# A change to a kernel

A Trainium2 kernel in raw Bass. Each change is traced through the code before it is run; then its result is given, and at the end why.

## The inputs

From the reference program:

~~~python
kernel_name = 'mk_xattn_ffn_d1_seqx_r4_8e2e26'
~~~

The reference program's inputs, by name, type and shape:

~~~text
x: float32 [4, 512, 256]
ctx_768: float32 [4, 512, 192]
L0_xattn_Wq: float32 [256, 256]
L0_xattn_bq: float32 [256]
L0_xattn_Wk: float32 [192, 256]
L0_xattn_bk: float32 [256]
L0_xattn_Wv: float32 [192, 256]
L0_xattn_bv: float32 [256]
L0_ffn_Wr: float32 [8, 256]
L0_ffn_W1: float32 [8, 1024, 256]
L0_ffn_b1: float32 [8, 1024]
L0_ffn_W2: float32 [8, 256, 1024]
L0_ffn_b2: float32 [8, 256]
~~~

## The kernel

This version passes the check below. Parts that the changes do not touch are left out, as marked.

~~~python
import math
from contextlib import ExitStack
import concourse.bass as bass
from concourse import mybir
F32 = mybir.dt.float32
F16 = mybir.dt.float16
BF16 = mybir.dt.bfloat16
I32 = mybir.dt.int32
ALU = mybir.AluOpType
ACT = mybir.ActivationFunctionType
AX = mybir.AxisListType
P = 128
B, LQ, D = 4, 512, 256
LK, TXT = 512, 192
E, M = 8, 1024
EPS = 1e-5
LEAST = -3e38
SCALE = float(D) ** -0.5
QT = LQ // P
KT = LK // P
NT = B * QT
DC = D // P
MC = M // P
TXT2 = TXT - P
FEAT = TXT + 1
PART = [P, FEAT - P]
N = NT * P
META = 4
ROW = D + META
TR = 2 * P
REGION = TR + N
UNITS = 2 * E
RING = 4
STAGE = list(range(RING + 1)) + [(u - RING - 1) % RING for u in range(RING + 1, UNITS)]
XBUF = 3
WARM2 = 5
WARM3 = 6
MQ = MC // 4
FIRST_E = E - 1
MINI = -(-((B - 2) * LQ - FIRST_E * (P - 1)) // P)
EARLY = -(-(2 * (B - 1) * LQ - MINI * P - E * (TR - 1)) // TR)
BLOCKS = (2 * N - MINI * P - EARLY * TR + E * (P - 1)) // P
SINGLES = E - 1
PAIRS = (BLOCKS - SINGLES) // 2
LATE = PAIRS + SINGLES
SLOTS = EARLY + LATE + MINI
# ... lines 47 to 53 stand in the diff
    singles = list(range(EARLY + PAIRS, EARLY + LATE))
    alone = EARLY + PAIRS - SINGLES - 1
    first = list(range(EARLY + LATE, SLOTS))
    return first + pairs[:alone] + [s for both in zip(pairs[alone:-1], singles) for s in both] + pairs[-1:]
TILES = expert_tiles()
NTILES = len(TILES)
LAST = NTILES - 1
def is_pair(t):
    return TILES[t] < EARLY + PAIRS
def halves(t):
    return 2 if is_pair(t) else 1
def width(t):
    return P * halves(t)
def chunks(t):
    return MQ * 2 // halves(t)
def groups(t):
    return MC // chunks(t)
BEFORE = [sum(halves(k) for k in range(t)) for t in range(NTILES + 1)]
GROUPS = [sum(groups(k) for k in range(t)) for t in range(NTILES + 1)]
def projection_order():
    def steps(name, b, count):
        return [(name, b, k) for k in range(count)]
    order = steps("a", 0, DC) + steps("qb", 0, 1)
    b = 0
    order += steps("v", 0, KT)[0:1] + steps("xt", 0, 2) + steps("v", 0, KT)[1:3] + steps("q", 0, 2)
    order += steps("v", 0, KT)[3:4] + steps("sum", 0, 1) + steps("xt", b + 1, 2) + steps("q", b + 1, 2)
    order += steps("sum", 1, 1) + steps("v", b + 1, KT)[0:2] + steps("v", b + 1, KT)[2:4]
    for b in range(1, B - 1):
        order += steps("x2t", b - 1, 2) + steps("sum", 2 * b, 1) + steps("logits", b - 1, 1) + steps("xt", b + 1, 2)
        order += steps("q", b + 1, 2) + steps("rank", b - 1, 1) + steps("sum", 2 * b + 1, 1) + steps("v", b + 1, KT)[0:2]
        order += steps("v", b + 1, KT)[2:4]
    b = B - 1
    order += steps("x2t", b - 1, 2) + steps("sum", 2 * b, 1) + steps("logits", b - 1, 1) + steps("rank", b - 1, 1)
    order += steps("sum", 2 * b + 1, 1) + steps("x2t", b, 2) + steps("logits", b, 1) + steps("rank", b, 1)
    return {use: n for n, use in enumerate(order)}
def taken_by_vector(use):
    return use[0] in ("rank", "sum", "qb") or use[0:2] == ("v", 0)
def build(nc, x, ctxT, WqT, bq, WkT, WvB, WrT, W1T, b1, W2T, b2, rows, out):
    uses = projection_order()
    with ExitStack() as ctx:
        def psum(name, shape, dt=F32):
            return ctx.enter_context(nc.psum_tensor(name, shape, dt))
        def sem(name):
            return ctx.enter_context(nc.semaphore(name))
# ... lines 98 to 104 left out
        before = sb("before", [P, P], BF16)
# ... lines 106 to 132 left out
        nextrow = sb("nextrow", [P, B + 1, E])
# ... lines 134 to 154 left out
        send = [sb(f"send{k}", [P, QT, ROW]) for k in range(2)]
# ... lines 156 to 168 left out
        place = sb("place", [P, B, 2, QT], I32)
        xm = sb("xm", [P, MB, 2, META])
# ... lines 171 to 212 left out
        o_ps = [psum(f"o_ps{i}", [P, 512]) for i in range(2)]
        h_ps = [s_ps[0], s_ps[1], t_ps[0], t_ps[1]]
        y_ps = o_ps
        wqk_in = sem("wqk_in")
        wv_in = sem("wv_in")
        ones_row = sem("ones_row")
        wr_in = sem("wr_in")
        b_in = sem("b_in")
        x_in = [sem(f"x_in{i}") for i in range(XBUF)]
        ctx_in = [sem(f"ctx_in{i}") for i in range(2)]
        b2_in = sem("b2_in")
        prep = sem("prep")
        busy_set = sem("busy_set")
        consts = sem("consts")
        qb_ready = sem("qb_ready")
        b1q_ready = sem("b1q_ready")
        proj_full = sem("proj_full")
        proj_free = [sem(f"proj_free{i}") for i in range(2)]
        stats1_ready = sem("stats1_ready")
        stats2_ready = sem("stats2_ready")
        ln_var = sem("ln_var")
        ln_rstd = sem("ln_rstd")
        xn_ready = sem("xn_ready")
        ln2_var = sem("ln2_var")
        ln2_rstd = sem("ln2_rstd")
        xn2_ready = sem("xn2_ready")
        s_full = sem("s_full")
        max_ready = sem("max_ready")
        p_ready = sem("p_ready")
        t_full = sem("t_full")
        pt_ready = sem("pt_ready")
        inv_ready = sem("inv_ready")
        o_full = sem("o_full")
        x2_ready = sem("x2_ready")
        gap_ready = sem("gap_ready")
        ratio_ready = sem("ratio_ready")
        row_split = sem("row_split")
        pads_set = sem("pads_set")
        chosen_ready = sem("chosen_ready")
        gate_ready = sem("gate_ready")
        sent = [sem(f"sent{i}") for i in range(2)]
        staged_in = [sem(f"staged_in{i}") for i in range(RING + 1)]
        squared = sem("squared")
        scale_ready = sem("scale_ready")
        down_ready = sem("down_ready")
        high_ready = sem("high_ready")
        low_ready = sem("low_ready")
        chain = sem("chain")
        tables_ready = sem("tables_ready")
        spare_set = sem("spare_set")
        stored = sem("stored")
        added = sem("added")
        xt_in = [sem(f"xt_in{i}") for i in range(XB)]
        meta_in = [sem(f"meta_in{i}") for i in range(MB)]
        h_full = sem("h_full")
        g_ready = sem("g_ready")
        gs_ready = sem("gs_ready")
        y_full = sem("y_full")
        y_ready = sem("y_ready")
        g_high = sem("g_high")
        y_biased = sem("y_biased")
        gated = sem("gated")
        warmed = sem("warmed")
        def bank_of(*use):
            return proj[uses[use] % 2]
        def unit_tiles(u):
            e = u // 2
            return (w1h[:, e, :], w1l[:, e, :]) if u % 2 == 0 else (w2h[:, e, :], w2l[:, e, :])
        def rows_in(t):
            return 16 * (t // XB + 1)
        def metas_in(t):
            return 16 * (t // MB + 1)
        def split_of(t, m):
            return GROUPS[t] + m // chunks(t) + 1
        block = ctx.enter_context(nc.Block())
        @block.sync
        def _(sp):
            def load_unit(u):
                earlier = [k for k in range(u) if STAGE[k] == STAGE[u]]
                if earlier:
                    sp.wait_ge(low_ready, earlier[-1] + 1)
                src = W1T[u // 2] if u % 2 == 0 else W2T[u // 2]
                c = DC if u % 2 == 0 else MC
                sp.dma_start(stages[STAGE[u]].rearrange("p (c n) -> p c n", c=c),
                             src.rearrange("(c p) n -> p c n", p=P)).then_inc(staged_in[STAGE[u]], 16)
            def load_ctx(b):
                if b >= 2:
                    sp.wait_ge(s_full, QT * (b - 1))
                sp.dma_start(ctx_sb[b % 2][:, 0, :], ctxT[b, 0:P, :]).then_inc(ctx_in[b % 2], 16)
                sp.dma_start(ctx_sb[b % 2][0:TXT2, 1, :], ctxT[b, P:TXT, :]).then_inc(ctx_in[b % 2], 16)
            def load_x(b):
                if b >= XBUF:
                    sp.wait_ge(xn2_ready, b - XBUF + 1)
                    sp.wait_ge(stored, 16 * (b - XBUF + 1))
                sp.dma_start(x_sb[b % XBUF], x[b].rearrange("(t p) d -> p t d", p=P)).then_inc(x_in[b % XBUF], 16)
            load_x(0)
            sp.dma_start(wqT_sb[:, :, 0:D], WqT.rearrange("(c p) n -> p c n", p=P)).then_inc(wqk_in, 16)
            sp.dma_start(wkT_sb[:, :, 0:FEAT], WkT.rearrange("(c p) n -> p c n", p=P)).then_inc(wqk_in, 16)
            load_ctx(0)
            sp.dma_start(wv_sb[:, 0, :], WvB[0:P, :]).then_inc(wv_in, 16)
            sp.dma_start(wv_sb[0:FEAT - P, 1, :], WvB[P:FEAT, :]).then_inc(wv_in, 16)
            load_unit(0)
            load_unit(1)
            load_x(1)
            sp.dma_start(wr_sb[:], WrT.rearrange("(c p) n -> p c n", p=P)).then_inc(wr_in, 16)
            load_unit(2)
            load_unit(3)
            load_ctx(1)
            load_unit(4)
            sp.wait_ge(proj_full, uses["qb", 0, 0] + 1)
            load_x(2)
            for u in range(5, UNITS):
                load_unit(u)
                if u == 6:
                    load_ctx(2)
                if u == 8:
                    load_x(3)
                if u == 10:
                    load_ctx(3)
            def load_rows(t):
                if t >= XB:
                    sp.wait_ge(h_full, GROUPS[t - XB + 1])
                if t >= MB:
                    sp.wait_ge(added, 16 * BEFORE[t - MB + 1])
                slot, wide = TILES[t], width(t)
                first = sp.value_load(row_of[0:1, slot:slot + 1], min_val=0, max_val=E * REGION - wide)
                sp.dma_start_transpose(xT[:, t % XB, :, 0:wide],
                                       rows[bass.ds(first, wide), 0:D].bitcast(F16)).then_inc(xt_in[t % XB], 16)
                sp.dma_start(xm[:, t % MB, 0:halves(t), :],
                             rows[bass.ds(first, wide), D:ROW].rearrange("(h p) d -> p h d", p=P)).then_inc(meta_in[t % MB], 16)
            sp.wait_ge(tables_ready, 1)
            sp.wait_ge(pads_set, 16 * E)
            for i in range(2):
                sp.wait_ge(sent[i], 16 * QT * 2)
# ... lines 347 to 357 stand in the diff
                sp.wait_ge(sent[i], 16 * QT * 4)
            for t in range(FIRST_LATE, NTILES):
                load_rows(t)
            sp.wait_ge(spare_set, 16)
            sp.wait_ge(stored, 16 * B)
            sp.wait_ge(added, 16 * BEFORE[NTILES])
        @block.gpsimd
        def _(pool):
            nc.gpsimd.memset(busy[:], 1.0).then_inc(busy_set, 1)
            nc.gpsimd.memset(ident[:], 0.0).then_inc(prep, 1)
            nc.gpsimd.memset(ones[:], 1.0).then_inc(prep, 1)
            nc.gpsimd.memset(send[0][:], 0.0).then_inc(prep, 1)
            nc.gpsimd.memset(ones32[:], 1.0)
            nc.gpsimd.memset(half[:], -0.5)
            nc.gpsimd.memset(euler[:], math.e)
            nc.gpsimd.memset(none[:], 0.0)
            nc.gpsimd.memset(again[:], 0.0)
            nc.gpsimd.memset(sq[:], 0.0)
            nc.gpsimd.memset(warm[:], 0.0)
            nc.gpsimd.memset(slot_min[:, PAIRS:LATE], float(PAIRS))
            nc.gpsimd.memset(slot_wide[:, 0:PAIRS], float(TR))
            nc.gpsimd.memset(slot_wide[:, PAIRS:LATE], float(P))
            exact = dict(allow_small_or_imprecise_dtypes=True)
            nc.gpsimd.iota(spare[:], pattern=[[P, 2]], base=N, channel_multiplier=1).then_inc(prep, 1)
            pool.wait_ge(prep, 4)
            nc.gpsimd.tensor_copy(send[0][:, 0:2, ROW - 1:ROW].bitcast(I32),
                                  spare[:].unsqueeze(2)).then_inc(prep, 1)
            nc.gpsimd.affine_select(out=ident[:], in_=ident[:], compare_op=ALU.not_equal, fill=1.0, base=0,
                                    pattern=[[-1, P]], channel_multiplier=1)
            nc.gpsimd.affine_select(out=before[:], in_=ones[:], compare_op=ALU.is_gt, fill=0.0, base=0,
                                    pattern=[[1, P]], channel_multiplier=-1)
            nc.gpsimd.iota(rank8[:], pattern=[[0, QT], [-1, E]], base=E, channel_multiplier=0, **exact)
            nc.gpsimd.iota(token[:], pattern=[[P, NT]], base=0, channel_multiplier=1)
            nc.gpsimd.iota(slot_no[:], pattern=[[1, EARLY]], base=0, channel_multiplier=0, **exact)
            nc.gpsimd.iota(slot_row[:], pattern=[[TR, EARLY]], base=0, channel_multiplier=0, **exact)
            nc.gpsimd.iota(slot_min[:, 0:PAIRS], pattern=[[1, PAIRS]], base=0, channel_multiplier=0, **exact)
            nc.gpsimd.iota(slot_add[:], pattern=[[1, LATE]], base=0, channel_multiplier=0, **exact)
            nc.gpsimd.iota(expert_no[:], pattern=[[1, E]], base=0, channel_multiplier=0, **exact)
            nc.gpsimd.iota(seg_no[:], pattern=[[1, SEG]], base=0, channel_multiplier=0, **exact)
            nc.gpsimd.iota(lane[:], pattern=[[P, 2]], base=0, channel_multiplier=1, **exact)
            nc.gpsimd.iota(base[:], pattern=[[REGION, E]], base=TR, channel_multiplier=0, **exact).then_inc(consts, 1)
            pool.wait_ge(consts, 1)
            def rsqrt(which, b, var, done):
                pool.wait_ge(var, b + 1)
                nc.gpsimd.tensor_tensor(rstd[:, which, b * QT:(b + 1) * QT], vare[:, which, b * QT:(b + 1) * QT],
                                        half[:, b * QT:(b + 1) * QT], ALU.pow).then_inc(done, 1)
# ... lines 404 to 413 stand in the diff
            for b in range(B):
                last = b == B - 1
                if not last:
                    rsqrt(0, b + 1, ln_var, ln_rstd)
                if not b:
                    pool.wait_ge(prep, 5)
                    for e in range(E):
                        pool.dma_start(rows[e * REGION:e * REGION + TR, :].rearrange("(h p) d -> p h d", p=P),
                                       send[0][:, 0:2, :]).then_inc(pads_set, 16)
                    pool.dma_start(out[N:N + TR, :].rearrange("(h p) d -> p h d", p=P),
# ... lines 424 to 435 stand in the diff
                    if r == 0:
                        pool.wait_ge(added, 16 * (BEFORE[t] + r))
                    pool.indirect_dma_start(out=out, out_offset=bass.IndirectOffsetOnAxis(
                                                ap=xm[:, t % MB, r, META - 1:META].bitcast(I32), axis=0),
                                            in_=y2[:, t % 2, r, :], in_offset=None, compute_op=ALU.add).then_inc(added, 16)
            second_over_first(B - 1)
# ... lines 442 to 450 stand in the diff
                scatter(t)
        @block.tensor
        def _(pe):
            pe.wait_ge(busy_set, 1)
            for k in range(WARM):
                nc.tensor.matmul(o_ps[0][:], busy[:, 0:P], busy[:], start=True, stop=True)
            def begin(use):
                n = uses[use]
                if n >= 2:
                    pe.wait_ge(proj_free[n % 2], n // 2)
                return proj[n % 2]
            def taken(use):
                pe.wait_ge(proj_free[uses[use] % 2], uses[use] // 2 + 1)
            def fold():
                pe.wait_ge(wqk_in, 32)
                for c in range(DC):
                    bank = begin(("a", 0, c))
                    for k in range(DC):
                        i = nc.tensor.matmul(bank[:, 0:FEAT], wqT_sb[:, k, c * P:(c + 1) * P], wkT_sb[:, k, 0:FEAT],
                                             start=(k == 0), stop=(k == DC - 1))
                    i.then_inc(proj_full, 1)
                pe.wait_ge(b_in, 32)
                bank = begin(("qb", 0, 0))
                for c in range(2):
                    for k in range(DC):
                        i = nc.tensor.matmul(bank[0:PART[c], c:c + 1], wkT_sb[:, k, c * P:c * P + PART[c]], bq_sb[:, k:k + 1],
                                             start=(k == 0), stop=(k == DC - 1))
                i.then_inc(proj_full, 1)
            def values(b, chunks=range(KT)):
                if b == 0:
                    pe.wait_ge(wv_in, 32)
                    pe.wait_ge(ones_row, 2)
                pe.wait_ge(ctx_in[b % 2], 32 * (b // 2 + 1))
                for k in chunks:
                    bank = begin(("v", b, k))
                    for t in range(2):
                        i = nc.tensor.matmul(bank[:, 0:D], ctx_sb[b % 2][0:PART[t], t, k * P:(k + 1) * P],
# ... lines 488 to 552 left out
            def ranks(b):
                bank = begin(("rank", b, 0))
                pe.wait_ge(chosen_ready, b + 1)
                m = chosen[:].rearrange("p q e -> p (q e)")
                n = QT * E
                nc.tensor.matmul(bank[:, 0:n], before[:], m, start=True, stop=False, skip_group_check=True)
                for k in range(1, QT):
                    nc.tensor.matmul(bank[:, k * E:n], ones[:], m[:, 0:n - k * E], start=False, stop=False,
                                     skip_group_check=True)
                for k in range(QT):
                    i = nc.tensor.matmul(bank[:, n:n + E], ones[:], m[:, k * E:(k + 1) * E], start=False,
                                         stop=(k == QT - 1), skip_group_check=True)
                i.then_inc(proj_full, 1)
# ... lines 566 to 602 left out
            for b in range(1, B - 1):
# ... lines 604 to 619 left out
                ranks(b - 1)
# ... lines 621 to 655 left out
            def expert(t):
                slot = TILES[t]
                if t == 0:
                    pe.wait_ge(tables_ready, 1)
                if t == MINI:
                    pe.wait_ge(tables_ready, 2)
                return pe.value_load(expert_of[0:1, slot:slot + 1], min_val=0, max_val=E - 1)
            def firsts(t, e, s):
                if t == 0:
                    pe.wait_ge(low_ready, 2 * FIRST_E - 1)
                if t == MINI:
                    pe.wait_ge(low_ready, UNITS - 1)
                for piece in range(2 * s * chunks(t), 2 * (s + 1) * chunks(t)):
                    hidden(t, e, piece)
            def seconds(t, e, r, s):
                if t == 0:
                    pe.wait_ge(low_ready, 2 * FIRST_E)
                if t == MINI:
                    pe.wait_ge(low_ready, UNITS)
                for m in range(s * chunks(t), (s + 1) * chunks(t)):
                    second(t, e, r, m)
            b = B - 1
            scores(b, 0)
            scores(b, 1)
            turn_normal(b - 1)
            add_all(2 * b)
            scores(b, 2)
            turn_probs(b, 0)
            logits(b - 1)
            turn_probs(b, 1)
            scores(b, 3)
            attend(b, 0)
            turn_probs(b, 2)
            attend(b, 1)
            ranks(b - 1)
            add_all(2 * b + 1)
            turn_probs(b, 3)
            attend(b, 2)
            attend(b, 3)
            e0 = expert(0)
            firsts(0, e0, 0)
# ... lines 697 to 704 stand in the diff
            seconds(1, e1, 0, 1)
            e2 = expert(2)
            logits(b)
            firsts(2, e2, 0)
# ... lines 709 to 715 stand in the diff
                    pe.wait_ge(tables_ready, 3)
# ... lines 717 to 737 stand in the diff
            act.dma_start(b1_sb[:], b1).then_inc(b_in, 16)
            def take(use, out_ap, in_ap, bias=None, scale=1.0):
                n = uses[use]
                if taken_by_vector(use):
                    return
                act.wait_ge(proj_full, n + 1)
                if bias is None:
                    nc.scalar.activation(out_ap, in_ap, ACT.Copy, scale=scale).then_inc(proj_free[n % 2], 1)
                else:
                    nc.scalar.activation(out_ap, in_ap, ACT.Identity, bias=bias, scale=scale).then_inc(proj_free[n % 2], 1)
            def soft(b, q):
                n = QT * b + q
                act.wait_ge(max_ready, n + 1)
                if n >= 2:
                    act.wait_ge(t_full, n - 1)
                nc.scalar.activation(probs[:, n % 2, :], s_ps[n % 2][:, 0:LK], ACT.Exp, bias=negmax[:, n:n + 1],
                                     accum_out=rowsum[:, n:n + 1]).then_inc(p_ready, 1)
            def take_turned(b, q):
                n = QT * b + q
                act.wait_ge(t_full, n + 1)
                if n >= 2:
                    act.wait_ge(o_full, n - 1)
                nc.scalar.activation(probsT[:, n % 2, :, :].rearrange("p a b -> p (a b)"), t_ps[n % 2][:],
                                     ACT.Copy).then_inc(pt_ready, 1)
            def square(u):
                if u == UNITS - 1:
                    act.wait_ge(xn_ready, B)
                    act.wait_ge(proj_full, uses["xt", B - 1, 1] + 1)
                if u == 0:
                    act.wait_ge(consts, 1)
                act.wait_ge(staged_in[STAGE[u]], 16 * STAGE[0:u + 1].count(STAGE[u]))
                nc.scalar.activation(unit_tiles(u)[u < UNITS - 1].bitcast(BF16), stages[STAGE[u]], ACT.Square,
                                     accum_out=sq[:, u, 0:1]).then_inc(squared, 1)
            def high(u):
                if u == UNITS - 2:
                    act.wait_ge(stored, 16 * (B - 1))
                act.wait_ge(scale_ready, u // 2 + 1)
# ... lines 775 to 829 left out
            for b in range(1, B - 1):
# ... lines 831 to 859 left out
            def expert(t):
                slot = TILES[t]
                if t == 0:
                    act.wait_ge(down_ready, 1)
                    act.wait_ge(tables_ready, 1)
                if t == MINI:
                    act.wait_ge(tables_ready, 2)
# ... lines 867 to 880 left out
            b = B - 1
# ... lines 882 to 899 left out
            e1 = expert(1)
# ... lines 901 to 903 left out
            gelu(1, 0, e1)
            store(b)
            gelu(1, 1, e1)
            turned_rows("x2t", b)
            take_logits(b)
            for t in range(MINI, NTILES):
                if t == FIRST_LATE:
                    act.wait_ge(tables_ready, 3)
                e = expert(t)
                for s in range(groups(t)):
                    gelu(t, s, e)
        @block.vector
        def _(dve):
# ... lines 917 to 946 left out
                nc.vector.tensor_copy(v_sb[:, k, :], proj[n % 2][:, 0:D]).then_inc(proj_free[n % 2], 1)
            def aggregate(which, b):
                dve.wait_ge((stats1_ready, stats2_ready)[which], QT * (b + 1))
                for q in range(QT):
                    i = nc.vector.bn_aggr(mv[:, which, QT * b + q, :], stats[:, which, QT * b + q, :])
                mark("moments", i)
            def add_eps(which, b):
                after("moments")
                tiles = slice(QT * b, QT * (b + 1))
                nc.vector.tensor_scalar(vare[:, which, tiles], mv[:, which, tiles, 1], EPS, None,
                                        ALU.add).then_inc((ln_var, ln2_var)[which], 1)
            def normal(which, b, q, dst, src):
                n = QT * b + q
                return nc.vector.tensor_scalar(dst, src, mv[:, which, n, 0:1], rstd[:, which, n:n + 1],
                                               ALU.subtract, ALU.mult)
            def ln1_moment(b, q):
                if q == 0:
                    dve.wait_ge(x_in[b % XBUF], 16 * (b // XBUF + 1))
                nc.vector.bn_stats(stats[:, 0, QT * b + q, :], x_sb[b % XBUF][:, q, :]).then_inc(stats1_ready, 1)
            def ln1_apply(b, q):
                if q == 0:
                    dve.wait_ge(ln_rstd, b + 1)
                    if b:
                        dve.wait_ge(proj_full, uses["xt", b - 1, 1] + 1)
                i = normal(0, b, q, xn[:, q, :], x_sb[b % XBUF][:, q, :])
                if q == QT - 1:
                    i.then_inc(xn_ready, 1)
            def ln2_apply(b):
                dve.wait_ge(ln2_rstd, b + 1)
                if b:
                    dve.wait_ge(proj_full, uses["x2t", b - 1, 1] + 1)
                    dve.wait_ge(row_split, 2 * b)
                for q in range(QT):
                    i = normal(1, b, q, xn2[:, q, :], x_sb[b % XBUF][:, q, :])
                i.then_inc(xn2_ready, 1)
            def halves_of(b):
                return (send[b % 2][:, :, k * (D // 2):(k + 1) * (D // 2)].bitcast(F16) for k in range(2))
            def rows_high(b):
                dve.wait_ge(xn2_ready, b + 1)
                if b >= 2:
                    dve.wait_ge(sent[b % 2], 32 * QT * (b // 2))
                if b == 0:
                    dve.wait_ge(pads_set, 16 * E)
                    dve.wait_ge(spare_set, 16)
                high, rest = halves_of(b)
                nc.vector.tensor_copy(high, xn2[:]).then_inc(row_split, 1)
            def rows_low(b):
                dve.wait_ge(row_split, 2 * b + 1)
                high, rest = halves_of(b)
                nc.vector.tensor_tensor(rest, xn2[:], high, ALU.subtract).then_inc(row_split, 1)
            def row_max(b, q):
                n = QT * b + q
                dve.wait_ge(s_full, n + 1)
                nc.vector.tensor_reduce(negmax[:, n:n + 1], s_ps[n % 2][:, 0:LK], AX.X, ALU.max,
                                        negate=True).then_inc(max_ready, 1)
            def invert(b, q):
                n = QT * b + q
                dve.wait_ge(p_ready, n + 1)
                nc.vector.reciprocal(rowinv[:, n:n + 1], rowsum[:, n:n + 1]).then_inc(inv_ready, 1)
            def residual(b, q):
                n = QT * b + q
                dve.wait_ge(inv_ready, n + 1)
                dve.wait_ge(o_full, n + 1)
                nc.vector.scalar_tensor_tensor(out=x_sb[b % XBUF][:, q, :], in0=o_ps[n % 2][:, 0:D], scalar=rowinv[:, n:n + 1],
                                               in1=x_sb[b % XBUF][:, q, :], op0=ALU.mult, op1=ALU.add).then_inc(x2_ready, 1)
            def ln2_moment(b, q):
                n = QT * b + q
                dve.wait_ge(x2_ready, n + 1)
                nc.vector.bn_stats(stats[:, 1, n, :], x_sb[b % XBUF][:, q, :]).then_inc(stats2_ready, 1)
            def scale_bounds(e):
                n = uses["sum", e, 0]
                both = slice(2 * e, 2 * e + 2)
                sums = proj[n % 2][:, 0:2]
                dve.wait_ge(proj_full, n + 1)
                if e == 0:
                    mark("b1_sum", nc.vector.tensor_copy(b1_sum[:], proj[n % 2][:, 2:2 + UNITS]))
                nc.vector.tensor_scalar(bound[:, both, 0], sums, 2.0, 2.0 ** -100, ALU.mult, ALU.max)
                after("b1_sum")
                nc.vector.scalar_tensor_tensor(out=bound[:, both, 1], in0=sums, scalar=4.0 * D,
                                               in1=b1_sum[:, both], op0=ALU.mult, op1=ALU.add).then_inc(proj_free[n % 2], 1)
            def scale_power(e):
# ... lines 1028 to 1055 left out
            def extra(b):
                return send[b % 2][:, :, D:ROW]
# ... lines 1058 to 1116 left out
            def gate_second(b):
                after("gate_first")
                nc.vector.tensor_tensor(extra(b)[:, :, 1], ratio[:], extra(b)[:, :, 0], ALU.mult)
            def place_next(b):
                n = uses["rank", b, 0]
                bank = proj[n % 2]
                dve.wait_ge(proj_full, n + 1)
                ahead = nextrow[:, b, :].unsqueeze(1).to_broadcast([P, QT, E])
                mark("next_at", nc.vector.tensor_tensor(next_at[:], bank[:, 0:QT * E].rearrange("p (q e) -> p q e", e=E),
                                                        ahead, ALU.add))
                nc.vector.tensor_tensor(nextrow[:, b + 1, :], bank[:, QT * E:QT * E + E], nextrow[:, b, :],
                                        ALU.add).then_inc(proj_free[n % 2], 1)
            def place_picks(b):
                after("next_at")
                nc.vector.tensor_tensor(place_of[:, 0], next_at[:], first_one, ALU.mult)
                mark("place_of", nc.vector.tensor_tensor(place_of[:, 1], next_at[:], second_one, ALU.mult))
            def place_sums(b):
                after("place_of")
                nc.vector.tensor_reduce(place[:, b, :, :], place_of[:], AX.X, ALU.max).then_inc(gate_ready, 1)
# ... lines 1136 to 1144 left out
            def first_have():
                counted(B - 3)
                mark("have", nc.vector.tensor_tensor(have[:, first], nextrow[:, B - 2, first], base[:, first], ALU.subtract))
# ... lines 1148 to 1158 left out
            def first_begin():
                after("last_whole")
                nc.vector.tensor_tensor(early_hot[:, 0:MINI, first], per_slot(slot_no[:, 0:MINI], MINI, FIRST_E),
                                        per_part(last_whole[:, first], MINI, FIRST_E), ALU.is_ge)
                mark("first_whole", nc.vector.tensor_tensor(first_whole[:, first], last_whole[:, first], whole_f[:, first],
                                                            ALU.subtract))
            def first_expert():
                after("first_whole")
                nc.vector.tensor_scalar(left[:, first], first_whole[:, first], -1.0, float(MINI), ALU.mult, ALU.add)
                nc.vector.scalar_tensor_tensor(out=start_row[:, first], in0=first_whole[:, first], scalar=-float(P),
                                               in1=base[:, first], op0=ALU.mult, op1=ALU.add)
                mark("early_expert", nc.vector.tensor_reduce(early_expert[:, 0:MINI], early_hot[:, 0:MINI, first], AX.X, ALU.add))
            def first_hot():
# ... lines 1172 to 1174 left out
                nc.vector.tensor_copy(expert_of[:, first_slots], early_expert[:, 0:MINI])
                nc.vector.tensor_scalar(rank_of[:, first_slots], early_expert[:, 0:MINI], -1.0, float(E), ALU.mult, ALU.add)
                mark("early_hot", nc.vector.tensor_tensor(early_hot[:, 0:MINI, first],
                                                          per_slot(early_expert[:, 0:MINI], MINI, FIRST_E),
                                                          per_part(expert_no[:, first], MINI, FIRST_E), ALU.is_equal))
            def first_rows():
# ... lines 1181 to 1183 left out
                mark("early_row", nc.vector.tensor_tensor(early_row[:, 0:MINI, first], early_hot[:, 0:MINI, first],
                                                          per_part(start_row[:, first], MINI, FIRST_E), ALU.mult))
            def first_at_row():
                after("early_row")
                mark("early_at", nc.vector.tensor_reduce(early_at[:, 0:MINI], early_row[:, 0:MINI, first], AX.X, ALU.add))
            def first_done():
                after("early_at")
                nc.vector.scalar_tensor_tensor(out=row_of[:, first_slots], in0=slot_no[:, 0:MINI], scalar=float(P),
                                               in1=early_at[:, 0:MINI], op0=ALU.mult, op1=ALU.add).then_inc(tables_ready, 1)
            def early_have():
                counted(B - 2)
                after("early_row")
                mark("have", nc.vector.tensor_tensor(have[:], nextrow[:, B - 1, :], rest2[:], ALU.subtract))
# ... lines 1197 to 1229 left out
            def early_done():
                after("early_at")
                nc.vector.tensor_tensor(row_of[:, 0:EARLY], early_at[:], slot_row[:], ALU.add).then_inc(tables_ready, 1)
            def late_table():
                end = nextrow[:, B, :]
# ... lines 1235 to 1255 left out
            def late_rows():
                end = nextrow[:, B, :]
# ... lines 1258 to 1272 left out
                nc.vector.tensor_copy(row_of[:, EARLY:EARLY + LATE], late_start[:]).then_inc(tables_ready, 1)
# ... lines 1274 to 1326 left out
            for b in range(1, B - 1):
# ... lines 1328 to 1374 left out
                place_next(b - 1)
                scale_bounds(2 * b + 1)
                gate_second(b - 1)
                place_picks(b - 1)
                invert(b, 3)
                place_sums(b - 1)
# ... lines 1381 to 1391 left out
            def split(t, s, e):
                if t == 0:
                    dve.wait_ge(low_ready, 2 * FIRST_E)
                dve.wait_ge(g_ready, GROUPS[t] + s + 1)
                m, n = slice(s * chunks(t), (s + 1) * chunks(t)), slice(0, width(t))
                by = up[:, bass.ds(e * 2, 1), 1:2].rearrange("p a n -> p (a n)").bitcast(F32)
                nc.vector.tensor_scalar(gh[:, t % 2, m, n], g[:, m, n], by, None, ALU.mult).then_inc(g_high, 1)
                dve.wait_ge(g_high, GROUPS[t] + s + 1)
                nc.vector.scalar_tensor_tensor(out=gl[:, t % 2, m, n], in0=g[:, m, n], scalar=by, in1=gh[:, t % 2, m, n],
                                               op0=ALU.mult, op1=ALU.subtract).then_inc(gs_ready, 1)
            def gate(t):
                dve.wait_ge(meta_in[t % MB], metas_in(t))
                slot, n = TILES[t], slice(0, halves(t))
                rank = rank_of[:, slot:slot + 1]
                first, second, choice = (xm[:, t % MB, n, c] for c in range(3))
# ... lines 1407 to 1429 left out
            def expert(t):
                slot = TILES[t]
                if t == 0:
                    dve.wait_ge(tables_ready, 1)
                if t == MINI:
                    dve.wait_ge(tables_ready, 2)
                return dve.value_load(expert_of[0:1, slot:slot + 1], min_val=0, max_val=E - 1)
            b = B - 1
# ... lines 1438 to 1479 left out
            place_next(b - 1)
            gate_second(b - 1)
            place_picks(b - 1)
            scale_bounds(2 * b + 1)
            place_sums(b - 1)
# ... lines 1485 to 1501 left out
            early_hots()
            low(u + 1, 0)
            ln2_moment(b, 3)
            early_rows()
            aggregate(1, b)
            early_ats()
            e0 = expert(0)
            low(u + 1, 1)
            add_eps(1, b)
            low(u + 2, 0)
            split(0, 0, e0)
            split(0, 1, e0)
            e1 = expert(1)
            early_done()
            ln2_apply(b)
            low(u + 2, 1)
            split(1, 0, e1)
            split(1, 1, e1)
            rows_high(b)
            low(u + 3, 0)
            low(u + 3, 1)
            gate(0)
            route_top(b)
            rows_low(b)
            route_less(b)
            result(0, 0, e0)
            route_first_at(b)
            route_first8(b)
            route_first_one(b)
            route_others(b)
            route_gap(b)
            e2 = expert(2)
            route_second_at(b)
            route_second_rank(b)
            route_second8(b)
            route_second_one(b)
            split(2, 0, e2)
            route_chosen(b)
# ... lines 1540 to 1553 stand in the diff
                    result(t - 1, halves(t - 1) - 1, before)
                if t + 1 == FIRST_LATE:
                    dve.wait_ge(tables_ready, 3)
                then = expert(t + 1)
                for s in range(groups(t + 1)):
                    split(t + 1, s, then)
                gate(t)
                if is_pair(t):
                    result(t, 0, now)
                if t == MINI:
                    late_table()
                if t == MINI + 1:
                    late_rows()
                before, now = now, then
            result(LAST - 2, halves(LAST - 2) - 1, before)
# ... lines 1569 to 1577 stand in the diff
            result(LAST, 1, then)
def kernel(x, ctx_768, L0_xattn_Wq, L0_xattn_bq, L0_xattn_Wk, L0_xattn_bk, L0_xattn_Wv, L0_xattn_bv,
           L0_ffn_Wr, L0_ffn_W1, L0_ffn_b1, L0_ffn_W2, L0_ffn_b2):
    import numpy as np
    from concourse import bacc
    from concourse.bass_utils import run_bass_kernel_spmd
    def lay(a, *axes):
        a = np.asarray(a)
        return np.ascontiguousarray(a.transpose(*axes) if axes else a)
    arrays = {
        "x": lay(x),
        "ctxT": lay(ctx_768, 0, 2, 1),
        "WqT": lay(L0_xattn_Wq, 1, 0),
        "bq": lay(np.asarray(L0_xattn_bq).reshape(DC, P), 1, 0),
        "WkT": lay(np.concatenate([np.asarray(L0_xattn_Wk), np.asarray(L0_xattn_bk)[None]]), 1, 0),
        "WvB": lay(np.concatenate([np.asarray(L0_xattn_Wv), np.asarray(L0_xattn_bv)[None]])),
        "WrT": lay(L0_ffn_Wr, 1, 0),
        "W1T": lay(L0_ffn_W1, 0, 2, 1),
        "b1": lay(np.asarray(L0_ffn_b1).reshape(E, MC, P), 2, 0, 1),
        "W2T": lay(L0_ffn_W2, 0, 2, 1),
        "b2": lay(L0_ffn_b2),
    }
    nc = bacc.Bacc("TRN2", target_bir_lowering=False, num_devices=1)
    args = [nc.dram_tensor(n, a.shape, mybir.dt.from_np(a.dtype), kind="ExternalInput").ap() for n, a in arrays.items()]
    out = nc.dram_tensor("out", (N + TR, D), F32, kind="ExternalOutput").ap()
    rows = nc.dram_tensor("rows", (E * REGION, ROW), F32).ap()
    build(nc, *args, rows, out)
    r = run_bass_kernel_spmd(nc, [arrays], core_ids=[0])
    return r.results[0]["out"][:N].reshape(B, LQ, D)
~~~

## The check

Each version is built for the chip and then run in the instruction-level simulator with its race detector on. The run must end, and the outputs must be finite and agree with the reference within bounds. A version can fail by a data race, a semaphore race, a deadlock, NaN or inf, wrong values, a read of memory that it has not written, or a refusal by the build. The simulator fills memory that was never written with NaN and refuses most reads of bytes that still belong to an earlier tile.

## Change 1, to the kernel above

~~~diff
--- before.py
+++ after.py
@@ -47,7 +47,7 @@
 FIRST_LATE = MINI + EARLY
 SEG = 2 * E
 XB = 2
-MB = 4
+MB = 6
 WARM = 14
 def expert_tiles():
     pairs = list(range(EARLY + PAIRS))
@@ -347,11 +347,12 @@
             sp.wait_ge(s_full, QT * B)
             load_rows(0)
             load_rows(1)
+            sp.wait_ge(tables_ready, 2)
+            sp.wait_ge(sent[0], 16 * QT * 4)
+            load_rows(MINI)
             sp.wait_ge(low_ready, UNITS - 1)
             sp.dma_start(b2_sb[:], b2.partition_broadcast(P)).then_inc(b2_in, 16)
-            sp.wait_ge(tables_ready, 2)
-            sp.wait_ge(sent[0], 16 * QT * 4)
-            for t in range(MINI, FIRST_LATE):
+            for t in range(MINI + 1, FIRST_LATE):
                 load_rows(t)
             sp.wait_ge(tables_ready, 3)
             for i in range(2):
@@ -404,10 +405,13 @@
             def second_over_first(b):
                 pool.wait_ge(gap_ready, b + 1)
                 nc.gpsimd.tensor_tensor(ratio[:], euler[:], gap[:], ALU.pow).then_inc(ratio_ready, 1)
-            def send_rows(b, k, tiles=range(QT)):
+            def send_rows(b, k, tiles=range(QT), paced=False):
                 pool.wait_ge(gate_ready, b + 1)
                 pool.wait_ge(row_split, 2 * (b + 1))
                 for q in tiles:
+                    behind = k * QT + q - 1
+                    if paced and behind > 0:
+                        pool.wait_ge(sent[b % 2], 16 * (2 * QT * (b // 2) + behind))
                     pool.indirect_dma_start(out=rows, out_offset=bass.IndirectOffsetOnAxis(ap=place[:, b, k, q:q + 1], axis=0),
                                             in_=send[b % 2][:, q, :], in_offset=None).then_inc(sent[b % 2], 16)
             rsqrt(0, 0, ln_var, ln_rstd)
@@ -424,12 +428,14 @@
                                    send[0][:, 0:2, 0:D]).then_inc(spare_set, 16)
                 if b:
                     second_over_first(b - 1)
-                    send_rows(b - 1, 0)
+                    send_rows(b - 1, 0, paced=last)
                 if not last:
                     rsqrt(1, b, ln2_var, ln2_rstd)
-                if b:
-                    send_rows(b - 1, 1)
+                    if b:
+                        send_rows(b - 1, 1)
+            send_rows(B - 2, 1, range(0, 2), paced=True)
             rsqrt(1, B - 1, ln2_var, ln2_rstd)
+            send_rows(B - 2, 1, range(2, QT), paced=True)
             def scatter(t):
                 for r in range(halves(t)):
                     pool.wait_ge(y_ready, BEFORE[t] + r + 1)
@@ -442,9 +448,13 @@
             pool.wait_ge(stored, 16 * (B - 1))
             pool.wait_ge(spare_set, 16)
             scatter(0)
-            send_rows(B - 1, 0)
-            send_rows(B - 1, 1)
-            for t in range(1, FIRST_LATE):
+            send_rows(B - 1, 0, range(0, 2), paced=True)
+            scatter(1)
+            send_rows(B - 1, 0, range(2, QT), paced=True)
+            send_rows(B - 1, 1, range(0, 2), paced=True)
+            scatter(2)
+            send_rows(B - 1, 1, range(2, QT), paced=True)
+            for t in range(3, FIRST_LATE):
                 scatter(t)
             pool.wait_ge(stored, 16 * B)
             for t in range(FIRST_LATE, NTILES):
@@ -697,8 +707,8 @@
             firsts(0, e0, 1)
             e1 = expert(1)
             firsts(1, e1, 0)
+            firsts(1, e1, 1)
             seconds(0, e0, 0, 0)
-            firsts(1, e1, 1)
             seconds(0, e0, 0, 1)
             turn_normal(b)
             seconds(1, e1, 0, 0)
@@ -709,7 +719,6 @@
             firsts(2, e2, 1)
             firsts(2, e2, 2)
             firsts(2, e2, 3)
-            ranks(b)
             now = e2
             for t in range(MINI, LAST - 1):
                 if t + 1 == FIRST_LATE:
@@ -717,21 +726,21 @@
                 then = expert(t + 1)
                 for s in range(groups(t + 1)):
                     firsts(t + 1, then, s)
+                    if t == MINI and s == 1:
+                        ranks(b)
                 for r in range(halves(t)):
                     for s in range(groups(t)):
                         seconds(t, now, r, s)
                 now = then
             then = expert(LAST)
-            firsts(LAST, then, 0)
-            firsts(LAST, then, 1)
+            for s in range(groups(LAST) - 1):
+                firsts(LAST, then, s)
             for s in range(groups(LAST - 1)):
                 seconds(LAST - 1, now, 0, s)
-            firsts(LAST, then, 2)
-            firsts(LAST, then, 3)
-            for k in range(2):
-                for r in range(2):
-                    seconds(LAST, then, r, 2 * k)
-                    seconds(LAST, then, r, 2 * k + 1)
+            firsts(LAST, then, groups(LAST) - 1)
+            for r in range(halves(LAST)):
+                for s in range(groups(LAST)):
+                    seconds(LAST, then, r, s)
         @block.scalar
         def _(act):
             act.dma_start(bq_sb[:], bq).then_inc(b_in, 16)
@@ -1540,14 +1549,14 @@
             split(2, 1, e2)
             gate_sum(b)
             split(2, 2, e2)
-            place_next(b)
             gate_first(b)
-            place_picks(b)
-            gate_second(b)
-            place_sums(b)
             gate(1)
             result(1, 0, e1)
+            gate_second(b)
             split(2, 3, e2)
+            place_next(b)
+            place_picks(b)
+            place_sums(b)
             before, now = e1, e2
             for t in range(MINI, LAST - 1):
                 if t > MINI:
@@ -1569,9 +1578,9 @@
             then = expert(LAST)
             split(LAST, 0, then)
             split(LAST, 1, then)
+            split(LAST, 2, then)
             gate(LAST - 1)
             result(LAST - 1, 0, now)
-            split(LAST, 2, then)
             split(LAST, 3, then)
             gate(LAST)
             result(LAST, 0, then)
~~~

### Trace

1. Hunks in order.
- `MB` 4 to 6: depth of `xm` and `meta_in`, and the lag of the `added` wait.
- sync: `load_rows(MINI)` and its two waits now precede the `low_ready` wait and the `b2_sb` load.
- gpsimd: `send_rows` gains `paced`, a wait on `sent[b % 2]`.
- gpsimd: the last batch's second half of sends is split around `rsqrt(1, B - 1)`.
- gpsimd: `scatter(1)` and `scatter(2)` move between the sends of batch 3.
- tensor: `firsts(1, e1, 1)` goes before `seconds(0, e0, 0, 0)`; `ranks(b)` moves into the loop; the tail is reordered.
- vector: `place_next`, `place_picks`, `place_sums` go after `split(2, 3, e2)`; `gate_second` goes after `result(1, 0, e1)`; `split(LAST, 2)` moves up.

2. Constants. `MINI` = ceil((1024 - 889)/128) = 2. `EARLY` = ceil((3072 - 256 - 2040)/256) = 4. `BLOCKS` = 3832 // 128 = 29, `SINGLES` = 7, `PAIRS` = 11, `LATE` = 18, `SLOTS` = 24. `TILES` starts 22, 23, 0, 1, 2, 3 and ends 13, 21, 14. So tiles 0 and 1 are single, 2 to 5 are pairs, 22 is single and `LAST` = 23 is a pair. `FIRST_LATE` = 6. A single has 2 groups of 4 chunks; a pair has 4 groups of 2.

3. `MB` = 6. Is an `xm` slot overwritten while the scatter reads its indices? Tile 6 reuses slot 0 and waits `added` for `16 * BEFORE[1]`, which covers tile 0. Tile 23 reuses the slot of 17 and waits `BEFORE[18]`, which covers 17. Each `scatter(t)` first waits `16 * BEFORE[t]`, so a later tile cannot fill that count. `meta_in` and `metas_in` follow `MB`. `xm` grows by 64 bytes per partition, two semaphores are added, and the space total cannot be formed from the printed lines.

4. sync. `load_rows(2)` waits `h_full` for `GROUPS[1]` = 2, met by tile 0's hidden groups. It also needs `tables_ready` 2 and `sent[0]` at 256. Can the delayed `b2_sb` load starve vector? `early_done` gives `tables_ready` 2 before `result(0, 0, e0)`. `sent[0]` gets 8 sends for batch 0 and 8 for batch 2, the last by `send_rows(B - 2, 1, range(2, QT))`, before `second_over_first(B - 1)`. Its only vector need is `ln2_var` 4 from `add_eps(1, b)`, also before `result(0, 0, e0)`. No cycle. The `low_ready` guard still stands before the `b2_sb` write.

5. gpsimd loop. For b = 0 nothing is sent; for b = 1, 2 the order is first half, `rsqrt(1, b)`, second half, as before. For b = 3: four sends, two, `rsqrt(1, 3)`, two. No send is lost or repeated.

6. Pace counts for b = 2: `sent[0]`, `16 * (8 + behind)`. k = 0, q = 0 and 1: no wait. q = 2: 144, with 10 sends issued (160). k = 1, q = 3: `behind` = 6, target 224, with 15 issued (240). Every target is reachable, so no hang. For b = 3 on `sent[1]` the base is also 8, from batch 1.

7. Can different increments meet a paced wait? At target 144 two sends may be in flight, and the Trainium skill's DMA page says completion is not ordered on a queue and that two DMAs on one semaphore can jointly fill a count. So the wait does not prove that one given send landed. Does anything rest on that? The next send reads another `send` column and another `place` column, neither rewritten by the sends. The readers wait for totals: sync for 256 on both, vector for 128 in `rows_high`. No data order hangs on the paced value. Whether the check calls the wait itself a semaphore race cannot be settled from these lines; this stays open.

8. Interleaved scatters. `scatter(1)` waits `y_ready` 2, from `result(1, 0, e1)`. Batch 3's first sends wait `gate_ready` 4, from `place_sums(b)`, which lies after that result. `scatter(2)` waits `y_ready` 3 and 4: `result(2, 0)` at t = 2 and `result(2, 1)` at the head of t = 3. Could those need the two sends queued behind it? Vector asks for `tables_ready` 3 only at t = 5, and that is given by `late_rows` at t = 3, from `nextrow`, not from the sends. Sync asks for `sent[1]` only before tile 6. `load_rows(3)` to `load_rows(5)` have no `added` wait. Thus the remaining sends are reached. For `out`, the wait on `stored` of 48 still precedes `scatter(0)`, and `stored` 64 precedes tile 6.

9. `ranks(b)`. PE runs `firsts(3, 0)` and `firsts(3, 1)` first. The body of `hidden` is left out; a group fills one 512-column bank, so four banks would put group (3, 1) on the bank of (2, 1), released by `gelu(2, 1)`. Scalar reaches that after `take_logits(b)`, and PE ran `logits(b)` earlier. `load_rows(3)` needs only `h_full` 4. `chosen_ready` 4 comes from `route_chosen(b)`, after `split(2, 0, e2)`, fed by `firsts(2, e2, 0)`. Vector then blocks in `place_next(b)` until PE finishes `ranks`, and PE needs no `split(3, *)` for that. The use is still the last of the proj order, after `logits`. This closes.

10. Vector data. `gate_second` keeps `after("gate_first")`, and still precedes `place_sums`, whose `then_inc(gate_ready, 1)` admits the sends. Does the gate land before the send? `split(2, 3)`, with its wait on its own `g_high`, and three further marked steps lie between. `late_table` still follows `place_next(b)` on the queue; its opening lines are left out.

11. PE start. `firsts(1, e1, 1)` is group 3 and would use `t_ps[1]`. Its last attention reader is the copy whose `pt_ready` `attend(b, 3)` consumes, presumably waited there though that body is unseen. Scalar and vector order is unchanged, and `seconds(0, ...)` merely starts later.

12. Tail. PE: `firsts(23, 0..2)`, `seconds(22, 0..1)`, `firsts(23, 3)`, `seconds(23)` half 0, then half 1. Vector takes `split(23, 2)` before `result(22, 0)`; its hidden group was issued before `seconds(22)`, so no cycle. `split(23, 3)` follows `result(22, 0)`, fed by `seconds(22)`, whose bank was released by `result(21, 0)`. Half 1 reuses the bank of `result(22, 0)`, already done. Each output bank accumulates m = 0 to 7 alone and in order, so no two groups share a bank.

13. Weighing. No deadlock and no unordered data access appears. The riskiest new access is `load_rows(MINI)` reading `rows` early, closed by `sp.wait_ge(sent[0], 16 * QT * 4)`. The remaining doubt is the paced wait of step 7, a possible semaphore race if the detector objects to a count with two sends in flight; no certain fault was found. The forecast is a pass, with C as the alternative.

Verdict before the run: it passes the check (chance of passing: 66 in 100).

### Result

The version failed with a semaphore race.

~~~text
SemaphoreRace: Pool (I-790) waits for semaphore $141 sent0 >= 144, which can be met by Pool (I-784) (incremented it to 144) and also by Pool (I-787) (incremented it to 160): on hardware the wait may pass after either.
~~~

## Trying a fix

Step 7 found it but left it open. Its target 144 on `sent0` is the message's: with ten sends issued, `I-784` or `I-787` may meet it. A repair must count every issued send; `q % 2 == 0` keeps two in flight and covers every paced call.

~~~diff
--- before.py
+++ after.py
@@ -410,6 +410,6 @@
                 pool.wait_ge(row_split, 2 * (b + 1))
                 for q in tiles:
-                    behind = k * QT + q - 1
-                    if paced and behind > 0:
+                    behind = k * QT + q
+                    if paced and behind > 0 and q % 2 == 0:
                         pool.wait_ge(sent[b % 2], 16 * (2 * QT * (b // 2) + behind))
                     pool.indirect_dma_start(out=rows, out_offset=bass.IndirectOffsetOnAxis(ap=place[:, b, k, q:q + 1], axis=0),
~~~

The paced targets become 160, 192 and 224 on each of `sent[0]` and `sent[1]`, with exactly 10, 12 and 14 sends issued. All increments are counted, and the next send follows the wait on the same engine, so no other increment can meet it. The totals 128 and 256 stay. No wait needs an unissued send, so no deadlock comes from it. A second fault in the moved `ranks(b)` or `MB` space remains possible. Chance of passing: 84 in 100.

The patched version passed the check.

The run confirms that `sent0` no longer raises the semaphore race and that no second fault shows; the patched version was not run on a chip. It is a cure: each paced wait counts all sends issued. It gives up the sliding overlap across a pair boundary, since both sends of a pair land before the next two start. The same line mends batch 3's calls on `sent[1]`, which no run tested alone. That a repair "must count every issued send" is too strict: a separate semaphore for each send in flight would also leave no other send to meet the wait.

## Why change 1 failed

A wait is sound where each increment it leaves out is ordered after the wait or after the increments it counts. The Trainium skill's DMA page denies that order to two DMAs in flight. Before the change the waits took whole batches, and `rows_high` held the next batch back until the earlier count had landed. By the printed code no bytes depend on the paced value; a chip would pace loosely (not run).

The trace in hindsight. Step 7 reached the exact place and then left it open: "Whether the check calls the wait itself a semaphore race cannot be settled from these lines". The check's terms include a semaphore race, and step 7's own question, "Can different increments meet a paced wait?", is the test for it. Step 6 already had the count of sends issued beside the target. Together these settle the case. Step 7 tested whether data depended on the wait, which decides harm on a chip and not whether the check passes. Step 13 then ranked as a mere doubt a fault that the Pool order itself makes: two sends issued with no wait between them, then a wait for one.

Step 10 also miscounts: after `split(2, 3, e2)` only `next_at` and `place_of` are marked, two steps and not three; `place_sums` increments `gate_ready` itself. Step 1 names the wrong batch: the sends split around `rsqrt(1, B - 1)` are those of `send_rows(B - 2, 1, ...)`, so batch 2 and not the last batch. Step 4 calls `ln2_var` the only vector need of batch 2's last sends, but `send_rows` also waits for `gate_ready` 3 and `row_split` 6; batch 2's first sends have already passed both waits on the same engine, so no cycle follows. Step 8 says that sync asks for `sent[1]` only before tile 6. That holds for the count 256; sync also asks for 128 before `load_rows(0)`, which batch 1 gives. The patched version leaves these places as they were and passes.

To carry over. When a change adds a wait for part of the DMAs in flight on one semaphore, list every increment that can reach the target: if more than one DMA can, and nothing orders them, it is a semaphore race, even where no data depends on it.
